# Rework of the start-up loads, the value staging buffer and re-layout DMAs, and the last tile's epilogue in a cross-attention plus layernorm kernel

A Trainium2 kernel in raw Bass, reviewed for correctness before it was run.

## The reference

~~~python
import numpy as np
import jax
import jax.numpy as jnp
def _softmax(x, axis=-1):
    return jax.nn.softmax(x, axis=axis)
def _gelu(x):
    return jax.nn.gelu(x, approximate=True)
def _silu(x):
    return jax.nn.silu(x)
def _sigmoid(x):
    return jax.nn.sigmoid(x)
def _layernorm(x, axis=-1, eps=1e-05):
    m = jnp.mean(x, axis=axis, keepdims=True)
    v = jnp.var(x, axis=axis, keepdims=True)
    return (x - m) / jnp.sqrt(v + eps)
def _scatter_add(tgt, idx, src, axis=0):
    return tgt.at[idx].add(src)
def _segment_sum(src, seg, n):
    return jax.ops.segment_sum(src, seg, n)
kernel_name = 'mk_xattn_seq_d1_seqx_r2_da25b8'
def setup_inputs(seed: int=0):
    np.random.seed(seed)
    _w = jnp.asarray
    def _rec_inputs():
        import jax
        import jax.numpy as jnp
        _rk = jax.random.key(seed)
        x = -0.0002928 + 1 * jax.random.normal(jax.random.fold_in(_rk, 1), (4, 2048, 512), jnp.float32)
        _lenS = 2048 - jax.random.randint(jax.random.fold_in(_rk, 7), (4,), 0, max(1, 2048 // 4) + 1, jnp.int32)
        _lenS2 = 77 - jax.random.randint(jax.random.fold_in(_rk, 8), (4,), 0, max(1, 77 // 4) + 1, jnp.int32)
        _ctx_1024P = jax.random.normal(jax.random.fold_in(_rk, 11), (4, 16, 512), jnp.float32)
        _ctx_1024c = jax.random.dirichlet(jax.random.fold_in(_rk, 511), 0.3 * jnp.ones((16,), jnp.float32), (4, 77))
        _ctx_1024t = jnp.einsum('bsk,bkd->bsd', _ctx_1024c, _ctx_1024P)
        _ctx_1024t = _ctx_1024t * jax.lax.rsqrt(jnp.mean(jnp.square(_ctx_1024t)) + 1e-12) * 0.953939
        ctx_1024 = -1.39393e-06 + 0.999914 * (_ctx_1024t + 0.3 * jax.random.normal(jax.random.fold_in(_rk, 611), (4, 77, 512), jnp.float32))
        _validS = jnp.arange(2048)[None, :] < _lenS[:, None]
        _validS2 = jnp.arange(77)[None, :] < _lenS2[:, None]
        _causal = jnp.tril(jnp.ones((2048, 2048), dtype=bool))
        mask_BxSxS2_bk1 = jnp.broadcast_to(_validS2[:, None, :], (4, 2048, 77))
        return (x, ctx_1024, mask_BxSxS2_bk1)
    x, ctx_1024, mask_BxSxS2_bk1 = _rec_inputs()
    def _L0_xattn_setup():
        import jax, jax.numpy as jnp
        import numpy as np
        B, S, D, H = (2, 1024, 512, 16)
        HD = D // H
        EPS = 1e-05
        key = jax.random.key(seed)
        ks = jax.random.split(key, 9)
        q = jax.random.normal(ks[0], (B, S, D), dtype=jnp.float32)
        k = jax.random.normal(ks[1], (B, S, D), dtype=jnp.float32)
        v = jax.random.normal(ks[2], (B, S, D), dtype=jnp.float32)
        sc = 1.0 / np.sqrt(D)
        wq = jax.random.normal(ks[3], (D, D), dtype=jnp.float32) * sc
        wk = jax.random.normal(ks[4], (D, D), dtype=jnp.float32) * sc
        wv = jax.random.normal(ks[5], (D, D), dtype=jnp.float32) * sc
        wo = jax.random.normal(ks[6], (D, D), dtype=jnp.float32) * sc
        gamma = jnp.ones((D,), dtype=jnp.float32)
        beta = jnp.zeros((D,), dtype=jnp.float32)
        causal = ~jnp.tril(jnp.ones((S, S), dtype=bool))
        mask = jnp.broadcast_to(causal, (B, S, S))
        return {'q': q, 'k': k, 'v': v, 'wq': wq, 'wk': wk, 'wv': wv, 'wo': wo, 'gamma': gamma, 'beta': beta, 'mask': mask}
    _L0_xattn_all = _L0_xattn_setup()
    _L0_xattn_in = {k: v for k, v in _L0_xattn_all.items() if k in ('wq', 'wk', 'wv', 'wo', 'gamma', 'beta')}
    del _L0_xattn_all
    return {'x': x, 'ctx_1024': ctx_1024, 'mask_BxSxS2_bk1': mask_BxSxS2_bk1, 'L0_xattn_wq': _L0_xattn_in['wq'], 'L0_xattn_wk': _L0_xattn_in['wk'], 'L0_xattn_wv': _L0_xattn_in['wv'], 'L0_xattn_wo': _L0_xattn_in['wo'], 'L0_xattn_gamma': _L0_xattn_in['gamma'], 'L0_xattn_beta': _L0_xattn_in['beta']}
def reference(x, ctx_1024, mask_BxSxS2_bk1, L0_xattn_wq, L0_xattn_wk, L0_xattn_wv, L0_xattn_wo, L0_xattn_gamma, L0_xattn_beta):
    import jax
    import jax.numpy as jnp
    def _L0_xattn_ref(q, k, v, wq, wk, wv, wo, gamma, beta, mask):
        import jax, jax.numpy as jnp
        import numpy as np
        B, S, D, H = (2, 1024, 512, 16)
        HD = D // H
        EPS = 1e-05
        Bq, Lq, _ = q.shape
        Lk = k.shape[1]
        qs = (q @ wq).reshape(Bq, Lq, H, HD).transpose(0, 2, 1, 3)
        ks_ = (k @ wk).reshape(Bq, Lk, H, HD).transpose(0, 2, 1, 3)
        vs = (v @ wv).reshape(Bq, Lk, H, HD).transpose(0, 2, 1, 3)
        scores = jnp.einsum('bhqd,bhkd->bhqk', qs, ks_) / jnp.sqrt(jnp.float32(HD))
        scores = jnp.where(mask[:, None, :, :], -jnp.inf, scores)
        attn_w = jax.nn.softmax(scores, axis=-1)
        attn = jnp.einsum('bhqk,bhkd->bhqd', attn_w, vs)
        attn = attn.transpose(0, 2, 1, 3).reshape(Bq, Lq, H * HD)
        out = attn @ wo + q
        mu = jnp.mean(out, axis=-1, keepdims=True)
        var = jnp.mean((out - mu) ** 2, axis=-1, keepdims=True)
        return (out - mu) / jnp.sqrt(var + EPS) * gamma + beta
    x = _L0_xattn_ref(x, ctx_1024, ctx_1024, L0_xattn_wq, L0_xattn_wk, L0_xattn_wv, L0_xattn_wo, L0_xattn_gamma, L0_xattn_beta, mask_BxSxS2_bk1)
    return x
_drawn_inputs = setup_inputs
def setup_inputs(seed=0):
    import zlib
    import numpy as np
    out = dict(_drawn_inputs(seed))
    spreads = {'L0_xattn_gamma': (1.0, 0.2), 'L0_xattn_beta': (0.0, 0.1)}
    factors = {}
    for name, (base, spread) in spreads.items():
        noise = np.random.default_rng([zlib.crc32(name.encode()), seed]).standard_normal(out[name].shape)
        drawn = base * np.exp(spread * noise) if base else spread * noise
        out[name] = jnp.asarray(drawn.astype(out[name].dtype))
    for name, factor in factors.items():
        out[name] = (out[name] * factor).astype(out[name].dtype)
    return out
~~~

## The kernel before

This version passed the check below.

~~~python
import numpy as np
import concourse.bass as bass
from concourse import mybir
from contextlib import ExitStack
P = 128
NB, LQ, D, H, HD, LK = 4, 2048, 512, 16, 32, 77
KT = D // P
T = NB * LQ // P
NBLK = T // 4
TB = LQ // P
GW = 4 * LK
NG = 4
HW = 8 * LK
HP = 640
VW = HD + 1
SCALE = float(np.float32(1.0) / np.sqrt(np.float32(HD)))
EPS = 1e-5
MASKED = -3.0e38
XR = 3
NX = 4
YS = 2
PT_GROUPS = [(0, [0, 1, 2]), (0, [3, 4]), (1, [0, 1, 2]), (1, [3, 4])]
def chunk_heads(c):
    last = min(P * (c + 1), HW) - 1
    return P * c // LK, last // LK - P * c // LK + 1
def v_pieces():
    for half in range(2):
        for c in range(5):
            h0, n = chunk_heads(c)
            for h in range(h0, h0 + n):
                a, z = max(P * c, LK * h), min(P * (c + 1), LK * (h + 1))
                yield 8 * half + h, a - LK * h, z - a, half, c, a - P * c, h - h0
def cross_attention_layernorm(nc, x, xT, ctxT, mask, wq, wk, wv, wo, gamma, beta, out):
    f32, f32r, bf16, u8 = mybir.dt.float32, mybir.dt.float32r, mybir.dt.bfloat16, mybir.dt.uint8
    ALU = mybir.AluOpType
    ACT = mybir.ActivationFunctionType
    AX = mybir.AxisListType
    x_v = x.rearrange("(t p) d -> t p d", p=P)
    out_v = out.rearrange("(t p) d -> t p d", p=P)
    def w_v(w):
        return w.rearrange("(k p) n -> p k n", p=P)
    ctx = ExitStack()
    with ctx:
        def sb(name, shape, dt=f32):
            return ctx.enter_context(nc.sbuf_tensor(name, shape, dt))
        def sem(name):
            return ctx.enter_context(nc.semaphore(name))
        wqh = sb("wqh", [P, KT, D], f32r)
        wql = sb("wql", [P, KT, D], f32r)
        woh = sb("woh", [P, KT, D], f32r)
        wol = sb("wol", [P, KT, D], f32r)
        kh = sb("kh", [P, NG, NB, GW], f32r)
        kl = sb("kl", [P, NG, NB, GW], f32r)
        vs = sb("vs", [LK, 2, H * VW])
        vb = sb("vb", [P, NB, 10, 3 * VW])
        msk = sb("msk", [P, 2, TB * LK], u8)
        mb = sb("mb", [P, 2, TB, LK], bf16)
        poison = sb("poison", [P, T])
        pf = sb("pf", [P, 2, TB])
        gam = sb("gam", [P, D])
        bet = sb("bet", [P, D])
        ident = sb("ident", [P, P])
        mhalf = sb("mhalf", [P, 1])
        xraw = sb("xraw", [P, NX, D])
        xh = sb("xh", [P, 2, KT, D], f32r)
        xl = sb("xl", [P, 2, KT, D], f32r)
        pr = sb("pr", [P, 2, 2, HP])
        nm = sb("nm", [P, 2, H])
        pts = sb("pts", [P, 10, P])
        rec = sb("rec", [P, 2, 8])
        ah = sb("ah", [P, KT, P], f32r)
        al = sb("al", [P, KT, P], f32r)
        xres = sb("xres", [P, XR, D])
        st = sb("st", [P, 2, 6])
        mv = sb("mv", [P, 2, 2])
        rs = sb("rs", [P, 2, 2])
        y = sb("y", [P, YS, D])
        with ExitStack() as start:
            def early(name, shape):
                return start.enter_context(nc.sbuf_tensor(name, shape, f32))
            wraw = early("wraw", [P, KT, D])
            wk_sb = early("wk_sb", [P, KT, D])
            wv_sb = early("wv_sb", [P, KT, D])
            ctx_sb = early("ctx_sb", [P, KT, NB * LK])
        qh1 = sb("qh1", [P, NG, D], f32r)
        qh0 = sb("qh0", [P, NG, D], f32r)
        ql0 = sb("ql0", [P, NG, D], f32r)
        ql1 = sb("ql1", [P, NG, D], f32r)
        qh, ql = (qh0, qh1), (ql0, ql1)
        att = sb("att", [P, D])
        z = sb("z", [P, D])
        bank = [ctx.enter_context(nc.psum_tensor(f"bank{i}", [P, 512], f32)) for i in range(8)]
        SB, PTB, AVB, MB = bank[0:2], bank[2:4], bank[4:6], bank[6:8]
        d_ctx, d_wk, d_wv, d_wq, d_wo = (sem(n) for n in ("d_ctx", "d_wk", "d_wv", "d_wq", "d_wo"))
        d_msk, d_gb = [sem(f"d_msk{i}") for i in range(2)], sem("d_gb")
        d_xt = [sem(f"d_xt{i}") for i in range(NX)]
        d_xr = [sem(f"d_xr{i}") for i in range(XR)]
        d_v = [sem(f"d_v{b}") for b in range(NB)]
        d_y = [sem(f"d_y{i}") for i in range(YS)]
        p_k, p_v, p_q, p_s, p_tp, p_pv, p_at, p_o = (
            sem(n) for n in ("p_k", "p_v", "p_q", "p_s", "p_tp", "p_pv", "p_at", "p_o"))
        a_w, a_k, a_v, a_xh, a_qh, a_pt, a_exp, a_ah = (
            sem(n) for n in ("a_w", "a_k", "a_v", "a_xh", "a_qh", "a_pt", "a_exp", "a_ah"))
        v_z, v_w, v_k, v_mb, v_pf, v_ql, v_st, v_max, v_rec, v_norm, v_al, v_res, v_bs, v_bn = (
            sem(n) for n in ("v_z", "v_w", "v_k", "v_mb", "v_pf", "v_ql", "v_st", "v_max", "v_rec", "v_norm", "v_al",
                             "v_res", "v_bs", "v_bn"))
        g_z, g_id, g_vz, g_w, g_xl, g_c, g_ap, g_y = (
            sem(n) for n in ("g_z", "g_id", "g_vz", "g_w", "g_xl", "g_c", "g_ap", "g_y"))
        misc = [("v", 2), ("v", 3)] + [("q", i) for i in range(4)]
        for t in range(T + 2):
            misc += [("a", t - 2)] if t >= 2 else []
            misc += [("q", t + 4)] if t + 4 < T else []
            misc += [("o", t - 2)] if t >= 2 else []
        place = {use: n for n, use in enumerate(misc)}
        def misc_bank(use):
            return MB[place[use] % 2]
        def misc_free(pe, use):
            n = place[use] - 2
            if n < 0:
                return
            kind, i = misc[n]
            reader = {"v": a_v, "q": v_ql, "a": v_al, "o": v_res}[kind]
            pe.wait_ge(reader, i + 1)
        block = ctx.enter_context(nc.Block())
        @block.sync
        def _(sp):
            sp.dma_start(ctx_sb[:], ctxT).then_inc(d_ctx, 16)
            sp.dma_start(wk_sb[:], w_v(wk)).then_inc(d_wk, 16)
            sp.dma_start(wv_sb[:], w_v(wv)).then_inc(d_wv, 16)
            sp.dma_start(wraw[:], w_v(wq)).then_inc(d_wq, 16)
            def load_slice(n):
                if n >= NX:
                    sp.wait_ge(g_xl, n - NX + 1)
                sp.dma_start(xraw[:, n % NX, :], xT[n // KT, :, n % KT, :]).then_inc(d_xt[n % NX], 16)
            def load_res(t):
                if t >= XR:
                    sp.wait_ge(v_res, t - XR + 1)
                sp.dma_start(xres[:, t % XR], x_v[t]).then_inc(d_xr[t % XR], 16)
            for n in range(4):
                load_slice(n)
            def load_mask(b):
                if b >= 2:
                    sp.wait_ge(v_mb, b - 1)
                sp.dma_start(msk[:, b % 2], mask[:, b * TB * LK:(b + 1) * TB * LK]).then_inc(d_msk[b % 2], 16)
            load_mask(0)
            sp.wait_ge(v_w, 1)
            sp.dma_start(wraw[:], w_v(wo)).then_inc(d_wo, 16)
            load_mask(1)
            for n in range(4, 8):
                load_slice(n)
            sp.wait_ge(g_vz, 1)
            for b in range(NB):
                sp.wait_ge(a_v, b + 1)
                for h, k0, n, half, c, p0, slot in v_pieces():
                    sp.dma_start(vb[p0:p0 + n, b, 5 * half + c, slot * VW:(slot + 1) * VW],
                                 vs[k0:k0 + n, b % 2, h * VW:(h + 1) * VW]).then_inc(d_v[b], 16)
                if b == 0:
                    for t in range(3):
                        load_res(t)
                    sp.dma_start(gam[:], gamma.partition_broadcast(P)).then_inc(d_gb, 16)
                    sp.dma_start(bet[:], beta.partition_broadcast(P)).then_inc(d_gb, 16)
            for n in range(8, 11):
                load_slice(n)
            for t in range(T + 3):
                if t + 11 < 4 * NBLK:
                    load_slice(t + 11)
                if 3 <= t < T:
                    load_res(t)
                if t in (TB, 2 * TB):
                    load_mask(t // TB + 1)
                if t >= 3:
                    o = t - 3
                    sp.wait_ge(g_y, o + 1)
                    sp.dma_start(out_v[o], y[:, o % YS]).then_inc(d_y[o % YS], 16)
            for i in range(YS):
                sp.wait_ge(d_y[i], 16 * len(range(i, T, YS)))
        @block.tensor
        def _(pe):
            pe.wait_ge(d_ctx, 16)
            pe.wait_ge(d_wk, 16)
            for g in range(NG):
                for k in range(KT):
                    last = nc.tensor.matmul(bank[g][:, 0:NB * LK], wk_sb[:, k, g * P:(g + 1) * P], ctx_sb[:, k, :],
                                            start=(k == 0), stop=(k == KT - 1))
                last.then_inc(p_k, 1)
            pe.wait_ge(d_wv, 16)
            for b in range(NB):
                for k in range(KT):
                    last = nc.tensor.matmul(bank[4 + b][0:LK, :], ctx_sb[:, k, b * LK:(b + 1) * LK], wv_sb[:, k, :],
                                            start=(k == 0), stop=(k == KT - 1))
                last.then_inc(p_v, 1)
            def project_q(i):
                blk, m = i // 4, i % 4
                misc_free(pe, ("q", i))
                pe.wait_ge(g_xl, 4 * (blk + 1))
                o = misc_bank(("q", i))
                n = 0
                for k in range(KT):
                    for w, s in ((wqh, xh), (wqh, xl), (wql, xh)):
                        last = nc.tensor.matmul(o[:], w[:, k, m * P:(m + 1) * P], s[:, blk % 2, k, :],
                                                start=(n == 0), stop=(n == 3 * KT - 1))
                        n += 1
                last.then_inc(p_q, 1)
            def scores(t, groups):
                blk, r = t // 4, t % 4
                for g in groups:
                    i = NG * t + g
                    pe.wait_ge(v_ql, 4 * blk + g + 1)
                    if i >= 2:
                        pe.wait_ge(v_st, i - 1)
                    o = SB[i % 2][:, 0:GW]
                    for n, (w, s) in enumerate(((qh, kh), (qh, kl), (ql, kh))):
                        last = nc.tensor.matmul(o, w[blk % 2][:, g, r * P:(r + 1) * P], s[:, g, t // TB, :],
                                                start=(n == 0), stop=(n == 2))
                    last.then_inc(p_s, 1)
            def transpose_p(t, G):
                half, chunks = PT_GROUPS[G]
                i = 4 * t + G
                pe.wait_ge(a_exp, NG * t + 2 * half + 2)
                if i >= 2:
                    pe.wait_ge(a_pt, i - 1)
                for j, c in enumerate(chunks):
                    last = nc.tensor.transpose(PTB[i % 2][:, j * P:(j + 1) * P], pr[:, t % 2, half, c * P:(c + 1) * P],
                                               ident[:])
                last.then_inc(p_tp, 1)
            def weigh_v(t, G):
                half, chunks = PT_GROUPS[G]
                if t % TB == 0 and G == 0:
                    pe.wait_ge(d_v[t // TB], 16 * len(list(v_pieces())))
                if G % 2 == 0 and t >= 1:
                    pe.wait_ge(v_norm, 2 * (t - 1) + half + 1)
                pe.wait_ge(a_pt, 4 * t + G + 1)
                for j, c in enumerate(chunks):
                    h0, n = chunk_heads(c)
                    last = nc.tensor.matmul(AVB[half][:, h0 * VW:(h0 + n) * VW], pts[:, 5 * half + c, :],
                                            vb[:, t // TB, 5 * half + c, 0:n * VW],
                                            start=(c == 0), stop=(c == 4), skip_group_check=True)
                last.then_inc(p_pv, 1)
            def transpose_a(t):
                misc_free(pe, ("a", t))
                pe.wait_ge(v_norm, 2 * (t + 1))
                o = misc_bank(("a", t))
                for k in range(KT):
                    last = nc.tensor.transpose(o[:, k * P:(k + 1) * P], att[:, k * P:(k + 1) * P], ident[:])
                last.then_inc(p_at, 1)
            def project_o(t):
                misc_free(pe, ("o", t))
                pe.wait_ge(v_al, t + 1)
                o = misc_bank(("o", t))
                n = 0
                for k in range(KT):
                    for w, s in ((ah, woh), (ah, wol), (al, woh)):
                        last = nc.tensor.matmul(o[:], w[:, k, :], s[:, k, :],
                                                start=(n == 0), stop=(n == 3 * KT - 1))
                        n += 1
                last.then_inc(p_o, 1)
            pe.wait_ge(a_w, 1)
            pe.wait_ge(v_w, 1)
            for i in range(4):
                project_q(i)
            pe.wait_ge(a_k, 16)
            pe.wait_ge(v_k, 16)
            pe.wait_ge(g_id, 2)
            for t in range(T + 2):
                if t < T:
                    scores(t, (0, 1))
                if 1 <= t <= T:
                    transpose_p(t - 1, 0)
                    transpose_p(t - 1, 1)
                if t >= 2:
                    transpose_a(t - 2)
                if t + 4 < T:
                    project_q(t + 4)
                if 1 <= t <= T:
                    weigh_v(t - 1, 0)
                    weigh_v(t - 1, 1)
                if t < T:
                    scores(t, (2, 3))
                if 1 <= t <= T:
                    transpose_p(t - 1, 2)
                    transpose_p(t - 1, 3)
                if t == 2:
                    pe.wait_ge(a_w, 2)
                    pe.wait_ge(g_w, 1)
                if t >= 2:
                    project_o(t - 2)
                if 1 <= t <= T:
                    weigh_v(t - 1, 2)
                    weigh_v(t - 1, 3)
        @block.scalar
        def _(act):
            def keep(dst, src):
                return nc.scalar.activation(dst, src, ACT.Copy)
            act.wait_ge(v_z, 1)
            for g in range(NG):
                act.wait_ge(p_k, g + 1)
                for j in range(4):
                    rows = slice(32 * j, 32 * j + 32)
                    keep(kh[rows, g, :, j * LK:(j + 1) * LK],
                         bank[g][rows, 0:NB * LK].rearrange("p (b k) -> p b k", b=NB)).then_inc(a_k, 1)
            act.wait_ge(d_wq, 16)
            keep(wqh[:], wraw[:]).then_inc(a_w, 1)
            def keep_x(n):
                act.wait_ge(d_xt[n % NX], 16 * (n // NX + 1))
                if n // KT >= 2:
                    act.wait_ge(p_q, 4 * (n // KT - 1))
                keep(xh[:, n // KT % 2, n % KT, :], xraw[:, n % NX, :]).then_inc(a_xh, 1)
            for n in range(4):
                keep_x(n)
            act.wait_ge(g_c, 1)
            for b in range(NB):
                act.wait_ge(p_v, b + 1)
                if b >= 2:
                    act.wait_ge(d_v[b - 2], 16 * len(list(v_pieces())))
                keep(vs[:, b % 2, :].rearrange("p (h e) -> p h e", h=H)[:, :, 0:HD],
                     bank[4 + b][0:LK, :].rearrange("p (h e) -> p h e", h=H)).then_inc(a_v, 1)
            act.wait_ge(d_wo, 16)
            keep(woh[:], wraw[:]).then_inc(a_w, 1)
            for n in range(4, 8):
                keep_x(n)
            def keep_q(i):
                blk, m = i // 4, i % 4
                act.wait_ge(p_q, i + 1)
                if i == 4:
                    act.wait_ge(g_w, 1)
                if blk >= 2:
                    act.wait_ge(p_s, 4 * NG * (blk - 1))
                keep(qh[blk % 2][:, m, :], misc_bank(("q", i))[:]).then_inc(a_qh, 1)
            def keep_pt(t, G):
                half, chunks = PT_GROUPS[G]
                i = 4 * t + G
                act.wait_ge(p_tp, i + 1)
                if t >= 1:
                    act.wait_ge(p_pv, i - 3)
                keep(pts[:, 5 * half + chunks[0]:5 * half + chunks[-1] + 1, :],
                     PTB[i % 2][:, 0:len(chunks) * P].rearrange("p (c q) -> p c q", q=P)).then_inc(a_pt, 1)
            def exps(t, g):
                act.wait_ge(v_max, NG * t + g + 1)
                for h in range(4 * g, 4 * g + 4):
                    s = pr[:, t % 2, h // 8, (h % 8) * LK:(h % 8 + 1) * LK]
                    last = nc.scalar.activation(s, s, ACT.Exp, bias=nm[:, t % 2, h:h + 1], scale=1.0)
                last.then_inc(a_exp, 1)
            for i in range(4):
                keep_q(i)
            for t in range(T + 2):
                if 1 <= t <= T:
                    keep_pt(t - 1, 0)
                    keep_pt(t - 1, 1)
                if t >= 2:
                    act.wait_ge(p_at, t - 1)
                    act.wait_ge(p_o, t - 2)
                    keep(ah[:], misc_bank(("a", t - 2))[:].rearrange("p (k q) -> p k q", k=KT)).then_inc(a_ah, 1)
                if t < T:
                    exps(t, 0)
                    exps(t, 1)
                if t + 4 < T:
                    keep_q(t + 4)
                if 1 <= t <= T:
                    keep_pt(t - 1, 2)
                    keep_pt(t - 1, 3)
                if t < T:
                    exps(t, 2)
                    exps(t, 3)
                if t + 8 < 4 * NBLK:
                    keep_x(t + 8)
        @block.vector
        def _(dve):
            nc.vector.memset(kh[:].bitcast(f32), 0.0).then_inc(v_z, 1)
            nc.vector.memset(pr[:, :, :, HW:HP], 0.0)
            dve.wait_ge(g_z, 1)
            dve.wait_ge(d_wq, 16)
            for g in range(NG):
                for j in range(4):
                    rows = slice(32 * j, 32 * j + 32)
                    dve.wait_ge(a_k, 4 * g + j + 1)
                    nc.vector.tensor_tensor(kl[rows, g, :, j * LK:(j + 1) * LK],
                                            bank[g][rows, 0:NB * LK].rearrange("p (b k) -> p b k", b=NB),
                                            kh[rows, g, :, j * LK:(j + 1) * LK].bitcast(f32),
                                            ALU.subtract).then_inc(v_k, 1)
            dve.wait_ge(a_w, 1)
            nc.vector.tensor_tensor(wql[:], wraw[:], wqh[:].bitcast(f32), ALU.subtract).then_inc(v_w, 1)
            def mask_bias(b):
                dve.wait_ge(d_msk[b % 2], 16 * (b // 2 + 1))
                nc.vector.tensor_scalar(mb[:, b % 2].rearrange("p t k -> p (t k)"), msk[:, b % 2],
                                        MASKED, None, ALU.mult)
                ts = slice(b * TB, (b + 1) * TB)
                nc.vector.tensor_reduce(pf[:, 0], msk[:, b % 2].rearrange("p (t k) -> p t k", k=LK), AX.X,
                                        ALU.min).then_inc(v_pf, 1)
                dve.wait_ge(v_pf, 2 * b + 1)
                nc.vector.tensor_scalar(pf[:, 1], pf[:, 0], MASKED, 10.0, ALU.mult, ALU.mult).then_inc(v_pf, 1)
                dve.wait_ge(v_pf, 2 * b + 2)
                nc.vector.tensor_tensor(poison[:, ts], pf[:, 1], pf[:, 1], ALU.subtract).then_inc(v_mb, 1)
            def low_q(i):
                blk, m = i // 4, i % 4
                dve.wait_ge(a_qh, i + 1)
                nc.vector.tensor_tensor(ql[blk % 2][:, m, :], misc_bank(("q", i))[:],
                                        qh[blk % 2][:, m, :].bitcast(f32), ALU.subtract).then_inc(v_ql, 1)
            def mask_max(t, groups):
                if groups[0] == 0:
                    dve.wait_ge(v_mb, t // TB + 1)
                    if t >= 2:
                        dve.wait_ge(p_tp, 4 * (t - 1))
                        dve.wait_ge(a_exp, NG * (t - 1))
                for g in groups:
                    i = NG * t + g
                    dve.wait_ge(p_s, i + 1)
                    s = pr[:, t % 2, g // 2, (g % 2) * GW:(g % 2 + 1) * GW].rearrange("p (h k) -> p h k", h=4)
                    nc.vector.scalar_tensor_tensor(
                        out=s, in0=SB[i % 2][:, 0:GW].rearrange("p (h k) -> p h k", h=4), scalar=SCALE,
                        in1=mb[:, t // TB % 2, t % TB, :].unsqueeze(1).broadcast_to([P, 4, LK]),
                        op0=ALU.mult, op1=ALU.add).then_inc(v_st, 1)
                for g in groups:
                    i = NG * t + g
                    dve.wait_ge(v_st, i + 1)
                    s = pr[:, t % 2, g // 2, (g % 2) * GW:(g % 2 + 1) * GW].rearrange("p (h k) -> p h k", h=4)
                    nc.vector.tensor_reduce(nm[:, t % 2, 4 * g:4 * g + 4], s, AX.X, ALU.max,
                                            negate=True).then_inc(v_max, 1)
            def normalise(t, half):
                dve.wait_ge(p_pv, 4 * t + 2 * half + 2)
                av = AVB[half][:, 0:8 * VW].rearrange("p (h e) -> p h e", h=8)
                nc.vector.reciprocal(rec[:, half, :], av[:, :, HD]).then_inc(v_rec, 1)
                dve.wait_ge(v_rec, 2 * t + half + 1)
                if t >= 1 and half == 0:
                    dve.wait_ge(p_at, t)
                nc.vector.tensor_tensor(att[:, half * 256:half * 256 + 256].rearrange("p (h e) -> p h e", h=8),
                                        av[:, :, 0:HD], rec[:, half, :].unsqueeze(2).broadcast_to([P, 8, HD]),
                                        ALU.mult).then_inc(v_norm, 1)
            def low_a(t):
                dve.wait_ge(a_ah, t + 1)
                nc.vector.tensor_tensor(al[:], misc_bank(("a", t))[:].rearrange("p (k q) -> p k q", k=KT),
                                        ah[:].bitcast(f32), ALU.subtract).then_inc(v_al, 1)
            def residual(t):
                dve.wait_ge(p_o, t + 1)
                dve.wait_ge(d_xr[t % XR], 16 * (t // XR + 1))
                if t >= 1:
                    dve.wait_ge(g_ap, t)
                nc.vector.tensor_tensor(z[:], misc_bank(("o", t))[:], xres[:, t % XR, :],
                                        ALU.add).then_inc(v_res, 1)
                dve.wait_ge(v_res, t + 1)
                nc.vector.bn_stats(st[:, t % 2], z[:]).then_inc(v_bs, 1)
                dve.wait_ge(v_bs, t + 1)
                nc.vector.bn_aggr(mv[:, t % 2], st[:, t % 2]).then_inc(v_bn, 1)
            mask_bias(0)
            for i in range(4):
                low_q(i)
            for t in range(T + 2):
                if t < T:
                    mask_max(t, (0, 1))
                if t >= 2:
                    low_a(t - 2)
                if t + 4 < T:
                    low_q(t + 4)
                if 1 <= t <= T:
                    normalise(t - 1, 0)
                if t < T:
                    mask_max(t, (2, 3))
                if t >= 2:
                    residual(t - 2)
                if t % TB == 8 and t // TB + 1 < NB:
                    mask_bias(t // TB + 1)
                if 1 <= t <= T:
                    normalise(t - 1, 1)
        @block.gpsimd
        def _(pool):
            nc.gpsimd.memset(kl[:].bitcast(f32), 0.0).then_inc(g_z, 1)
            nc.gpsimd.memset(vs[:].rearrange("p b (h e) -> p b h e", h=H)[:, :, :, HD:VW], 1.0).then_inc(g_c, 1)
            nc.gpsimd.memset(vb[:], 0.0).then_inc(g_vz, 1)
            nc.gpsimd.memset(mhalf[:], -0.5)
            nc.gpsimd.memset(ident[:], 0.0).then_inc(g_id, 1)
            pool.wait_ge(g_id, 1)
            nc.gpsimd.affine_select(out=ident[:], in_=ident[:], compare_op=ALU.not_equal, fill=1.0, base=0,
                                    pattern=[[-1, P]], channel_multiplier=1).then_inc(g_id, 1)
            def low_x(n):
                pool.wait_ge(a_xh, n + 1)
                if n // KT >= 2:
                    pool.wait_ge(p_q, 4 * (n // KT - 1))
                nc.gpsimd.tensor_tensor(xl[:, n // KT % 2, n % KT, :], xraw[:, n % NX, :],
                                        xh[:, n // KT % 2, n % KT, :].bitcast(f32), ALU.subtract).then_inc(g_xl, 1)
            for n in range(4):
                low_x(n)
            pool.wait_ge(a_w, 2)
            nc.gpsimd.tensor_tensor(wol[:], wraw[:], woh[:].bitcast(f32), ALU.subtract).then_inc(g_w, 1)
            for n in range(4, 8):
                low_x(n)
            pool.wait_ge(d_gb, 32)
            for t in range(T + 2):
                if t + 8 < 4 * NBLK:
                    low_x(t + 8)
                if t < 2:
                    continue
                o = t - 2
                e, w = o % 2, o % YS
                pool.wait_ge(v_bn, o + 1)
                nc.gpsimd.tensor_scalar(rs[:, e, 0:1], mv[:, e, 1:2], EPS, poison[:, o:o + 1], ALU.add,
                                        ALU.add).then_inc(g_c, 1)
                pool.wait_ge(g_c, 1 + 4 * o + 1)
                nc.gpsimd.tensor_tensor(rs[:, e, 1:2], rs[:, e, 0:1], mhalf[:], ALU.pow).then_inc(g_c, 1)
                pool.wait_ge(g_c, 1 + 4 * o + 2)
                if o >= YS:
                    pool.wait_ge(d_y[w], 16 * (o // YS))
                nc.gpsimd.tensor_scalar(y[:, w], z[:], mv[:, e, 0:1], rs[:, e, 1:2],
                                        ALU.subtract, ALU.mult).then_inc(g_ap, 1)
                pool.wait_ge(g_ap, o + 1)
                nc.gpsimd.tensor_tensor(y[:, w], y[:, w], gam[:], ALU.mult).then_inc(g_c, 2)
                pool.wait_ge(g_c, 1 + 4 * o + 4)
                nc.gpsimd.tensor_tensor(y[:, w], y[:, w], bet[:], ALU.add).then_inc(g_y, 1)
def kernel(x, ctx_1024, mask_BxSxS2_bk1, L0_xattn_wq, L0_xattn_wk, L0_xattn_wv, L0_xattn_wo,
           L0_xattn_gamma, L0_xattn_beta):
    import concourse.bacc as bacc
    from concourse.bass_utils import run_bass_kernel_spmd
    nc = bacc.Bacc("TRN2", target_bir_lowering=False, num_devices=1)
    c = np.ascontiguousarray
    x2 = np.asarray(x).reshape(NB * LQ, D)
    arrays = {
        "x": c(x2),
        "xT": c(x2.reshape(NBLK, 512, KT, P).transpose(0, 3, 2, 1)),
        "ctxT": c(np.asarray(ctx_1024).reshape(NB * LK, KT, P).transpose(2, 1, 0)),
        "mask": c(np.asarray(mask_BxSxS2_bk1).reshape(T, P, LK).transpose(1, 0, 2).reshape(P, T * LK)),
        "wq": c(L0_xattn_wq), "wk": c(L0_xattn_wk), "wv": c(L0_xattn_wv), "wo": c(L0_xattn_wo),
        "gamma": c(L0_xattn_gamma), "beta": c(L0_xattn_beta),
    }
    args = [nc.dram_tensor(n, a.shape, mybir.dt.from_np(a.dtype), kind="ExternalInput").ap() for n, a in arrays.items()]
    out = nc.dram_tensor("out", [NB * LQ, D], mybir.dt.float32, kind="ExternalOutput").ap()
    cross_attention_layernorm(nc, *args, out)
    r = run_bass_kernel_spmd(nc, [arrays], core_ids=[0])
    return r.results[0]["out"].reshape(NB, LQ, D)
~~~

## The change

The change shortens the two ends of the kernel. At the start, the context and key-weight loads are split by contraction slice so that the key projection can begin on the first slice. The value staging buffer holds all four batches and both head halves, so 12 DMAs fill `vb` instead of 96; it shares space with buffers that are used only later. The low part of `wo` moves from GpSimd to VectorE, and VectorE also finishes the last tile's normalisation so that the tail does not wait on the slower engine.

~~~diff
--- before.py
+++ after.py
@@ -23,14 +23,13 @@
 def chunk_heads(c):
     last = min(P * (c + 1), HW) - 1
     return P * c // LK, last // LK - P * c // LK + 1
 def v_pieces():
-    for half in range(2):
-        for c in range(5):
-            h0, n = chunk_heads(c)
-            for h in range(h0, h0 + n):
-                a, z = max(P * c, LK * h), min(P * (c + 1), LK * (h + 1))
-                yield 8 * half + h, a - LK * h, z - a, half, c, a - P * c, h - h0
+    for c in range(5):
+        h0, n = chunk_heads(c)
+        for h in range(h0, h0 + n):
+            a, z = max(P * c, LK * h), min(P * (c + 1), LK * (h + 1))
+            yield h, a - LK * h, z - a, c, a - P * c, h - h0
 def cross_attention_layernorm(nc, x, xT, ctxT, mask, wq, wk, wv, wo, gamma, beta, out):
     f32, f32r, bf16, u8 = mybir.dt.float32, mybir.dt.float32r, mybir.dt.bfloat16, mybir.dt.uint8
     ALU = mybir.AluOpType
     ACT = mybir.ActivationFunctionType
@@ -50,9 +49,8 @@
         woh = sb("woh", [P, KT, D], f32r)
         wol = sb("wol", [P, KT, D], f32r)
         kh = sb("kh", [P, NG, NB, GW], f32r)
         kl = sb("kl", [P, NG, NB, GW], f32r)
-        vs = sb("vs", [LK, 2, H * VW])
         vb = sb("vb", [P, NB, 10, 3 * VW])
         msk = sb("msk", [P, 2, TB * LK], u8)
         mb = sb("mb", [P, 2, TB, LK], bf16)
         poison = sb("poison", [P, T])
@@ -81,8 +79,9 @@
             wraw = early("wraw", [P, KT, D])
             wk_sb = early("wk_sb", [P, KT, D])
             wv_sb = early("wv_sb", [P, KT, D])
             ctx_sb = early("ctx_sb", [P, KT, NB * LK])
+            vs = early("vs", [LK, NB, 2, 8 * VW])
         qh1 = sb("qh1", [P, NG, D], f32r)
         qh0 = sb("qh0", [P, NG, D], f32r)
         ql0 = sb("ql0", [P, NG, D], f32r)
         ql1 = sb("ql1", [P, NG, D], f32r)
@@ -90,23 +89,24 @@
         att = sb("att", [P, D])
         z = sb("z", [P, D])
         bank = [ctx.enter_context(nc.psum_tensor(f"bank{i}", [P, 512], f32)) for i in range(8)]
         SB, PTB, AVB, MB = bank[0:2], bank[2:4], bank[4:6], bank[6:8]
-        d_ctx, d_wk, d_wv, d_wq, d_wo = (sem(n) for n in ("d_ctx", "d_wk", "d_wv", "d_wq", "d_wo"))
+        d_k = [sem(f"d_k{k}") for k in range(KT)]
+        d_wv, d_wq, d_wo = (sem(n) for n in ("d_wv", "d_wq", "d_wo"))
         d_msk, d_gb = [sem(f"d_msk{i}") for i in range(2)], sem("d_gb")
         d_xt = [sem(f"d_xt{i}") for i in range(NX)]
         d_xr = [sem(f"d_xr{i}") for i in range(XR)]
-        d_v = [sem(f"d_v{b}") for b in range(NB)]
+        d_v = sem("d_v")
         d_y = [sem(f"d_y{i}") for i in range(YS)]
         p_k, p_v, p_q, p_s, p_tp, p_pv, p_at, p_o = (
             sem(n) for n in ("p_k", "p_v", "p_q", "p_s", "p_tp", "p_pv", "p_at", "p_o"))
         a_w, a_k, a_v, a_xh, a_qh, a_pt, a_exp, a_ah = (
             sem(n) for n in ("a_w", "a_k", "a_v", "a_xh", "a_qh", "a_pt", "a_exp", "a_ah"))
-        v_z, v_w, v_k, v_mb, v_pf, v_ql, v_st, v_max, v_rec, v_norm, v_al, v_res, v_bs, v_bn = (
+        v_z, v_w, v_k, v_mb, v_pf, v_ql, v_st, v_max, v_rec, v_norm, v_al, v_res, v_bs, v_bn, v_y = (
             sem(n) for n in ("v_z", "v_w", "v_k", "v_mb", "v_pf", "v_ql", "v_st", "v_max", "v_rec", "v_norm", "v_al",
-                             "v_res", "v_bs", "v_bn"))
-        g_z, g_id, g_vz, g_w, g_xl, g_c, g_ap, g_y = (
-            sem(n) for n in ("g_z", "g_id", "g_vz", "g_w", "g_xl", "g_c", "g_ap", "g_y"))
+                             "v_res", "v_bs", "v_bn", "v_y"))
+        g_z, g_id, g_vz, g_xl, g_c, g_ap, g_y = (
+            sem(n) for n in ("g_z", "g_id", "g_vz", "g_xl", "g_c", "g_ap", "g_y"))
         misc = [("v", 2), ("v", 3)] + [("q", i) for i in range(4)]
         for t in range(T + 2):
             misc += [("a", t - 2)] if t >= 2 else []
             misc += [("q", t + 4)] if t + 4 < T else []
@@ -123,10 +123,11 @@
             pe.wait_ge(reader, i + 1)
         block = ctx.enter_context(nc.Block())
         @block.sync
         def _(sp):
-            sp.dma_start(ctx_sb[:], ctxT).then_inc(d_ctx, 16)
-            sp.dma_start(wk_sb[:], w_v(wk)).then_inc(d_wk, 16)
+            for k in range(KT):
+                sp.dma_start(ctx_sb[:, k, :], ctxT[:, k, :]).then_inc(d_k[k], 16)
+                sp.dma_start(wk_sb[:, k, :], w_v(wk)[:, k, :]).then_inc(d_k[k], 16)
             sp.dma_start(wv_sb[:], w_v(wv)).then_inc(d_wv, 16)
             sp.dma_start(wraw[:], w_v(wq)).then_inc(d_wq, 16)
             def load_slice(n):
                 if n >= NX:
@@ -142,24 +143,23 @@
                 if b >= 2:
                     sp.wait_ge(v_mb, b - 1)
                 sp.dma_start(msk[:, b % 2], mask[:, b * TB * LK:(b + 1) * TB * LK]).then_inc(d_msk[b % 2], 16)
             load_mask(0)
+            for n in range(4, 8):
+                load_slice(n)
             sp.wait_ge(v_w, 1)
             sp.dma_start(wraw[:], w_v(wo)).then_inc(d_wo, 16)
+            sp.wait_ge(g_vz, 1)
+            sp.wait_ge(a_v, NB)
+            vb_v = vb[:].rearrange("p b (f c) e -> p b f c e", f=2)
+            for h, k0, n, c, p0, slot in v_pieces():
+                sp.dma_start(vb_v[p0:p0 + n, :, :, c, slot * VW:(slot + 1) * VW],
+                             vs[k0:k0 + n, :, :, h * VW:(h + 1) * VW]).then_inc(d_v, 16)
+            for t in range(3):
+                load_res(t)
+            sp.dma_start(gam[:], gamma.partition_broadcast(P)).then_inc(d_gb, 16)
+            sp.dma_start(bet[:], beta.partition_broadcast(P)).then_inc(d_gb, 16)
             load_mask(1)
-            for n in range(4, 8):
-                load_slice(n)
-            sp.wait_ge(g_vz, 1)
-            for b in range(NB):
-                sp.wait_ge(a_v, b + 1)
-                for h, k0, n, half, c, p0, slot in v_pieces():
-                    sp.dma_start(vb[p0:p0 + n, b, 5 * half + c, slot * VW:(slot + 1) * VW],
-                                 vs[k0:k0 + n, b % 2, h * VW:(h + 1) * VW]).then_inc(d_v[b], 16)
-                if b == 0:
-                    for t in range(3):
-                        load_res(t)
-                    sp.dma_start(gam[:], gamma.partition_broadcast(P)).then_inc(d_gb, 16)
-                    sp.dma_start(bet[:], beta.partition_broadcast(P)).then_inc(d_gb, 16)
             for n in range(8, 11):
                 load_slice(n)
             for t in range(T + 3):
                 if t + 11 < 4 * NBLK:
@@ -169,21 +169,24 @@
                 if t in (TB, 2 * TB):
                     load_mask(t // TB + 1)
                 if t >= 3:
                     o = t - 3
-                    sp.wait_ge(g_y, o + 1)
+                    if o < T - 1:
+                        sp.wait_ge(g_y, o + 1)
+                    else:
+                        sp.wait_ge(v_y, 3)
                     sp.dma_start(out_v[o], y[:, o % YS]).then_inc(d_y[o % YS], 16)
             for i in range(YS):
                 sp.wait_ge(d_y[i], 16 * len(range(i, T, YS)))
         @block.tensor
         def _(pe):
-            pe.wait_ge(d_ctx, 16)
-            pe.wait_ge(d_wk, 16)
-            for g in range(NG):
-                for k in range(KT):
-                    last = nc.tensor.matmul(bank[g][:, 0:NB * LK], wk_sb[:, k, g * P:(g + 1) * P], ctx_sb[:, k, :],
-                                            start=(k == 0), stop=(k == KT - 1))
-                last.then_inc(p_k, 1)
+            for k in range(KT):
+                pe.wait_ge(d_k[k], 32)
+                for g in range(NG):
+                    mm = nc.tensor.matmul(bank[g][:, 0:NB * LK], wk_sb[:, k, g * P:(g + 1) * P], ctx_sb[:, k, :],
+                                          start=(k == 0), stop=(k == KT - 1))
+                    if k == KT - 1:
+                        mm.then_inc(p_k, 1)
             pe.wait_ge(d_wv, 16)
             for b in range(NB):
                 for k in range(KT):
                     last = nc.tensor.matmul(bank[4 + b][0:LK, :], ctx_sb[:, k, b * LK:(b + 1) * LK], wv_sb[:, k, :],
@@ -224,10 +227,10 @@
                                                ident[:])
                 last.then_inc(p_tp, 1)
             def weigh_v(t, G):
                 half, chunks = PT_GROUPS[G]
-                if t % TB == 0 and G == 0:
-                    pe.wait_ge(d_v[t // TB], 16 * len(list(v_pieces())))
+                if t == 0 and G == 0:
+                    pe.wait_ge(d_v, 16 * len(list(v_pieces())))
                 if G % 2 == 0 and t >= 1:
                     pe.wait_ge(v_norm, 2 * (t - 1) + half + 1)
                 pe.wait_ge(a_pt, 4 * t + G + 1)
                 for j, c in enumerate(chunks):
@@ -280,9 +283,9 @@
                     transpose_p(t - 1, 2)
                     transpose_p(t - 1, 3)
                 if t == 2:
                     pe.wait_ge(a_w, 2)
-                    pe.wait_ge(g_w, 1)
+                    pe.wait_ge(v_w, 2)
                 if t >= 2:
                     project_o(t - 2)
                 if 1 <= t <= T:
                     weigh_v(t - 1, 2)
@@ -309,21 +312,20 @@
                 keep_x(n)
             act.wait_ge(g_c, 1)
             for b in range(NB):
                 act.wait_ge(p_v, b + 1)
-                if b >= 2:
-                    act.wait_ge(d_v[b - 2], 16 * len(list(v_pieces())))
-                keep(vs[:, b % 2, :].rearrange("p (h e) -> p h e", h=H)[:, :, 0:HD],
+                keep(vs[:, b].rearrange("p f (h e) -> p (f h) e", h=8)[:, :, 0:HD],
                      bank[4 + b][0:LK, :].rearrange("p (h e) -> p h e", h=H)).then_inc(a_v, 1)
-            act.wait_ge(d_wo, 16)
-            keep(woh[:], wraw[:]).then_inc(a_w, 1)
+                if b == 1:
+                    act.wait_ge(d_wo, 16)
+                    keep(woh[:], wraw[:]).then_inc(a_w, 1)
             for n in range(4, 8):
                 keep_x(n)
             def keep_q(i):
                 blk, m = i // 4, i % 4
                 act.wait_ge(p_q, i + 1)
                 if i == 4:
-                    act.wait_ge(g_w, 1)
+                    act.wait_ge(v_w, 2)
                 if blk >= 2:
                     act.wait_ge(p_s, 4 * NG * (blk - 1))
                 keep(qh[blk % 2][:, m, :], misc_bank(("q", i))[:]).then_inc(a_qh, 1)
             def keep_pt(t, G):
@@ -392,8 +394,10 @@
                 nc.vector.tensor_tensor(poison[:, ts], pf[:, 1], pf[:, 1], ALU.subtract).then_inc(v_mb, 1)
             def low_q(i):
                 blk, m = i // 4, i % 4
                 dve.wait_ge(a_qh, i + 1)
+                if i == 4:
+                    dve.wait_ge(d_v, 16 * len(list(v_pieces())))
                 nc.vector.tensor_tensor(ql[blk % 2][:, m, :], misc_bank(("q", i))[:],
                                         qh[blk % 2][:, m, :].bitcast(f32), ALU.subtract).then_inc(v_ql, 1)
             def mask_max(t, groups):
                 if groups[0] == 0:
@@ -439,8 +443,20 @@
                 dve.wait_ge(v_res, t + 1)
                 nc.vector.bn_stats(st[:, t % 2], z[:]).then_inc(v_bs, 1)
                 dve.wait_ge(v_bs, t + 1)
                 nc.vector.bn_aggr(mv[:, t % 2], st[:, t % 2]).then_inc(v_bn, 1)
+                if t == T - 1:
+                    w = t % YS
+                    dve.wait_ge(g_c, 1 + 4 * t + 2)
+                    dve.wait_ge(d_y[w], 16 * (t // YS))
+                    nc.vector.tensor_scalar(y[:, w], z[:], mv[:, t % 2, 0:1], rs[:, t % 2, 1:2],
+                                            ALU.subtract, ALU.mult).then_inc(v_y, 1)
+                    dve.wait_ge(v_y, 1)
+                    nc.vector.tensor_tensor(y[:, w], y[:, w], gam[:], ALU.mult).then_inc(v_y, 1)
+                    dve.wait_ge(v_y, 2)
+                    nc.vector.tensor_tensor(y[:, w], y[:, w], bet[:], ALU.add).then_inc(v_y, 1)
+            dve.wait_ge(a_w, 2)
+            nc.vector.tensor_tensor(wol[:], wraw[:], woh[:].bitcast(f32), ALU.subtract).then_inc(v_w, 1)
             mask_bias(0)
             for i in range(4):
                 low_q(i)
             for t in range(T + 2):
@@ -462,9 +478,9 @@
                     normalise(t - 1, 1)
         @block.gpsimd
         def _(pool):
             nc.gpsimd.memset(kl[:].bitcast(f32), 0.0).then_inc(g_z, 1)
-            nc.gpsimd.memset(vs[:].rearrange("p b (h e) -> p b h e", h=H)[:, :, :, HD:VW], 1.0).then_inc(g_c, 1)
+            nc.gpsimd.memset(vs[:].rearrange("p b f (h e) -> p (b f h) e", h=8)[:, :, HD:VW], 1.0).then_inc(g_c, 1)
             nc.gpsimd.memset(vb[:], 0.0).then_inc(g_vz, 1)
             nc.gpsimd.memset(mhalf[:], -0.5)
             nc.gpsimd.memset(ident[:], 0.0).then_inc(g_id, 1)
             pool.wait_ge(g_id, 1)
@@ -477,10 +493,8 @@
                 nc.gpsimd.tensor_tensor(xl[:, n // KT % 2, n % KT, :], xraw[:, n % NX, :],
                                         xh[:, n // KT % 2, n % KT, :].bitcast(f32), ALU.subtract).then_inc(g_xl, 1)
             for n in range(4):
                 low_x(n)
-            pool.wait_ge(a_w, 2)
-            nc.gpsimd.tensor_tensor(wol[:], wraw[:], woh[:].bitcast(f32), ALU.subtract).then_inc(g_w, 1)
             for n in range(4, 8):
                 low_x(n)
             pool.wait_ge(d_gb, 32)
             for t in range(T + 2):
@@ -494,8 +508,10 @@
                 nc.gpsimd.tensor_scalar(rs[:, e, 0:1], mv[:, e, 1:2], EPS, poison[:, o:o + 1], ALU.add,
                                         ALU.add).then_inc(g_c, 1)
                 pool.wait_ge(g_c, 1 + 4 * o + 1)
                 nc.gpsimd.tensor_tensor(rs[:, e, 1:2], rs[:, e, 0:1], mhalf[:], ALU.pow).then_inc(g_c, 1)
+                if o == T - 1:
+                    break
                 pool.wait_ge(g_c, 1 + 4 * o + 2)
                 if o >= YS:
                     pool.wait_ge(d_y[w], 16 * (o // YS))
                 nc.gpsimd.tensor_scalar(y[:, w], z[:], mv[:, e, 0:1], rs[:, e, 1:2],
~~~

## The check

The check is the build for the chip, then a run in the instruction-level simulator with its race detector on. The run must end, and the outputs must be finite and agree with the reference within bounds. The ways it can end:

A. it passes
B. a data race: two accesses to the same memory (SBUF, PSUM or DRAM) that nothing orders, a PSUM bank conflict among them
C. a semaphore race: a wait that different increments can meet, or an increment or clear that is not ordered with a wait and can change what the wait sees
D. deadlock or hang: instructions wait on each other for ever, whether the build finds the cycle, the simulator stops, or the run times out
E. NaN or inf turns up in an output or on the way
F. wrong values: finite, but they differ from the reference by more than the check allows
G. a read of memory that was never written or still holds another tile's data, or an access out of bounds
H. the build refuses the kernel: no space, an operand or instruction that the hardware rules do not allow, or a check of the builder such as low-precision accumulation
I. the chip stops the program with an error

## The review, before the run

**Riskiest place: `vs` is now an early buffer that later tensors overlay.** Per partition, `wraw`, `wk_sb` and `wv_sb` take 8192 bytes each, `ctx_sb` 4928 and `vs` 8448. So `vs` lies at 29504..37952 of the region. The later set places `ql1` at 24576..32768, `att` at 32768..34816 and `z` at 34816..36864, so all three overlay `vs`.
- The readers of `vs` are the `v_pieces()` DMAs. `low_q(4)` is the first write to `ql1`, and it waits `d_v` at `16 * len(list(v_pieces()))`.
- `att` and `z` are first written by VectorE later in program order, at t=1 and t=2. `att` also follows `p_pv`, which follows PE's own `d_v` wait.
- The writers of `vs` are covered: Pool memset, `g_c`, ACT, `a_v`, `sp.wait_ge(a_v, NB)`, DMA, `d_v`.
- `qh1` overlays `wraw`. Its last reader is now VectorE's `wol` subtract, and `keep_q(4)` waits `v_w` 2.

**SBUF space.** The long-lived tensors come to about 171.3 KB (decimal). The peak is about 209.3 KB, against 212.4 KB before. It fits under about 208 KiB.

**`d_v` count.** Chunks hold 2, 3, 2, 3 and 2 heads, so there are 12 DMAs and 192 increments. Both waits ask for all 192, so no partial completion can satisfy them.

**DMA shapes.** Destination and source are both `[n, 4, 2, 33]`. In `vb`, the b stride 990 is 2×495; in `vs`, 528 is 2×264. The two middle dims therefore merge into 8, leaving three. A builder that did not merge them might refuse four dims, so this is the main build risk. Index `f*5+c` matches `5 * half + c` in `weigh_v`. Partitions come from dim 0 only.

**Views of `vs`.** `(b f h)` and `(f h)` have uniform stride 33, and head 8f+h matches the bank columns. Columns 0:32 come from ACT and column 32 from Pool, so no byte the DMAs read is unwritten.

**Key projection.** Four accumulation groups are open at once, but each has its own bank. The Trainium skill's PSUM page limits the clear done by a starting matmul to its own bank, so the groups cannot disturb each other. `p_k` still rises four times, in order of g. Each `d_k[k]` gets two DMAs and is waited at 32, the full sum.

**Start-up cycles.**
- `load_slice(4..7)` needs `g_xl` 1..4, from ACT's `keep_x(0..3)` and Pool. Neither needs `wo` for this.
- SP's `v_w` 1 needs `a_w` 1, the key copies and Pool's `g_z` 1.
- ACT's `d_wo` wait after b=1 needs that `v_w` 1.
- VectorE's `a_w` 2 wait needs ACT to pass two value copies, which depend on PE and on Pool's `g_c` 1.
- SP's `a_v` 4 wait follows these. Pool's `d_gb` wait comes after `low_x(7)`, so slices 8..11 can load.
- VectorE's `d_v` wait at t=0 depends on nothing VectorE does later. No cycle is found.

**PSUM reuse.** Banks 6 and 7 are reused after `a_v` 3 and 4. AVB follows `d_v`, hence `a_v` 4. SB and PTB follow `a_k` and `v_k` 16.

**Last tile, t=63.**
- Pool stops after the power op, with `g_c` at 1+252+2 = 255. VectorE waits exactly that value. It follows `v_bn` 64 and Pool's `d_gb`, so `mv`, `rs`, `gam` and `bet` are ordered.
- Slot `y[:, 1]` was stored for o=1,3,..,61, which is 31 stores or 496, matching `16 * (t // YS)`.
- `g_ap` reaches 63, as `residual(63)` needs. Each VectorE step waits `v_y` for the one before, as the skill's VectorE page requires for same-engine reads.
- SP waits `v_y` 3 for o=63 and `g_y` up to 63 before that. The final `d_y` waits still expect 32 stores each.

**Numerics.** The arithmetic and the per-bank accumulation order are unchanged. The poison term for o=63 still enters through Pool's `rs`.

Least trust: the overlay of `vs` by `ql1`, `att` and `z`, then the four-dim DMA.

A 89%, B 4%, C 1%, D 1.5%, E 0.5%, F 1%, G 0.5%, H 2%, I 0.5%.

Forecast: A.

## The result

The version passed the check.

## Why

No try with a part left out is shown. The pass itself is the only result, and the reasons below come from reading the code.

**`vs` under later tensors.** With tensors placed in code order, `vs` lies at bytes 29504..37952 of the early region. `ql1` lies at 24576..32768, `att` at 32768..34816 and `z` at 34816..36864. The last readers of `vs` are the 12 DMAs of `v_pieces()`. Both `weigh_v(0, 0)` on PE and `low_q(4)` on VectorE wait `d_v` at `16 * len(list(v_pieces()))`, which is 192, the full sum.

The overlay is ordered twice. Each `m` slice of `ql1` is 2048 bytes, so m=0 and m=1 cover 24576..28672 and only reach old `ctx_sb`. The first write of `ql1` into bytes of `vs` is m=2, that is `low_q(6)` at t=2. It follows `project_q(6)`, which PE issues after the `d_v` wait at t=1. `att` is first written at t=1 after `p_pv`, and `z` at t=2, later in VectorE order. By this count the wait in `low_q` is a second guard (not run without it).

Declaring `vs` first among the early buffers would have put it under `qh1` and the start of `qh0`. ACT writes those in `keep_q`, which waits `p_q` and `v_w` but never `d_v`. That would be a data race (not run).

**Space.** The peak is about 209,300 bytes per partition, below about 208 KiB. A long-lived `vs` of the new size would have given about 216,700 bytes, so the overlay is what makes it fit.

**`wraw`.** It holds `wq`, then `wo`. The second load waits `v_w` 1, after both reads of `wq`. The `wo` readers are ACT's `woh` copy and VectorE's `wol` subtract, now the second `v_w`. `keep_q(4)`, the first write to `qh1` over it, has `act.wait_ge(v_w, 2)`. This wait too has a second guard: `project_q(4)`, whose `p_q` `keep_q(4)` waits for, itself waits `v_ql` 3, and `low_q(2)` stands after the `wol` subtract in VectorE order (not run without it).

**Start-up order.** SP runs `load_slice(4..7)`, then waits `v_w` 1 and issues `wo`. Those slices need `g_xl` 1 to 4, fed by `keep_x(0..3)`, which ACT runs before its `d_wo` wait. One more slice at that place would close a cycle. SP would stand in `load_slice(8)`, before the `wo` load, waiting for `g_xl` 5. That needs `keep_x(4)`, which stands after ACT's wait on `d_wo` (not run).

**Key projection.** The k loop is now outside the g loop, so four groups are open together. Each owns one of `bank[0]` to `bank[3]`, so no start clears another's bits. `d_k[k]` gets two DMAs and is waited at 32.

**Value layout.** The 12 DMAs carry all batches and both halves. `(f c)` gives `5 * half + c`, the index `weigh_v` uses, and `(f h)` keeps 8f+h, the column order of the bank. Each piece takes n rows from `k0` of `vs` to `p0` of `vb` through dim 0.

**Last tile.** Pool breaks after the power op with `g_c` at 1 + 4·63 + 2 = 255, the value VectorE waits for. Slot 1 of `y` has 31 earlier stores, 496 counts, equal to `16 * (t // YS)`. `v_y` is waited between the dependent steps, and SP waits for 3. Had SP kept waiting `g_y` 64, it would have hung, since Pool stops at 63 (not run).

**Not settled.** The pass does not show the addresses used, nor whether the four-dimension DMA patterns were merged or accepted as written. It gives no times and no error margin.

## On a chip

The pass leaves open the chip's real timing, the speed of the short 132-byte runs in the value DMAs, and the chip's own rounding of the float32r matmuls; no chip run is shown. By the Trainium skill's "DMA: Bandwidth & Descriptors", only a semaphore's full count proves that data has landed; by the code, `d_k` and `d_v` are both waited at their full sums.

## The review in hindsight

The forecast was right. The deciding step was placing the overlay in bytes and finding that every `vs` reader is covered by `d_v` at 192 before `ql1`, `att` or `z` is written. The start-up walk, engine by engine, and the 255 and 496 counts of the last tile closed the other doubts.

One point was coarser than it could be. "`low_q(4)` is the first write to `ql1`" is true, but that slice covers bytes 24576..26624, which belonged to `ctx_sb`. Splitting `ql1` by `m` shows that `ql1` first touches `vs` bytes at `low_q(6)`, already ordered through PE's own wait. The conclusion does not change, but the place named as least trusted had two guards rather than one.

The doubt about four-dimension DMAs was fair; the code alone does not decide it, and the build accepted them.

## What to carry to other kernels

When a buffer moves into space shared with later tensors, write down the byte ranges, slice by slice. For each later write that lands on it, find the wait that follows every reader of the buffer, DMA reads included. When loads are moved ahead of a wait, count how many can be issued before a slot must be freed by an engine that itself waits on a later load. When the last trip of a loop moves to another engine, recount every semaphore the old engine no longer raises.
